# A change to a kernel

A Trainium2 kernel in raw Bass. Each change is traced through the code before it is run; then its result is given, and at the end why.

## The inputs

From the reference program:

~~~python
kernel_name = 'mk_flamingo_gated_d1_seqx_r8_630d84'
~~~

The reference program's inputs, by name, type and shape:

~~~text
x: float32 [32, 64, 256]
ctx_2048: float32 [32, 64, 256]
mask_BxS2_bk0: bool [32, 64]
g_xattn: float32 [1]
g_ffn: float32 [1]
L0_ffn_router_w: float32 [256, 8]
L0_ffn_gate_w: float32 [8, 256, 512]
L0_ffn_up_w: float32 [8, 256, 512]
L0_ffn_down_w: float32 [8, 512, 256]
~~~

## The kernel

This version passes the check below. Parts that the changes do not touch are left out, as marked.

~~~python
from contextlib import ExitStack
import concourse.bass as bass
from concourse import mybir
from concourse.alu_op_type import AluOpType as ALU
F32 = mybir.dt.float32
F32R = mybir.dt.float32r
BF16 = mybir.dt.bfloat16
F16 = mybir.dt.float16
I32 = mybir.dt.int32
ACT = mybir.ActivationFunctionType
AX = mybir.AxisListType
P = 128
NEG = -1e30
EPS = 1e-5
ROUND = 1.5 * 2.0 ** 30
class Steps:
    def __init__(self, engine, sem):
        self.engine, self.sem, self.n = engine, sem, 0
    def mark(self, instruction):
        instruction.then_inc(self.sem, 1)
        self.n += 1
        return self.n
    def met(self, step):
        self.engine.wait_ge(self.sem, step)
    def done(self, instruction):
        self.met(self.mark(instruction))
def wait(engine, sem, value):
    if value > 0:
        engine.wait_ge(sem, value)
def gated_block(nc, x, ctx, ctx_t, mask, gates_in, router_w, gate_w, up_w, down_w, out):
    B, S, D = x.shape
    E, _, I = gate_w.shape
    TOK = B * S
    T = TOK // P
    PAIRS = T // 2
    KD, KI = D // P, I // P
    CAP = 2 * P + 32
    NB = 3
    ROWS = (P, P, CAP - 2 * P)
    BASE = NB * E
    OVER = 14
    SL = BASE + OVER
    FAR = 2048
    EARLY = 4
    T1 = 2 * EARLY
    X0, RS, NBIAS, ROWW = E, E + D, E + D + 1, E + D + 2
    COLS = D + 2
    PARTS = 3
    WM = KD * I
    RING, RAW, RC, XR = 3, 2, 3, 4
    WX = NB * P
    C0, CW, C1, SW = 0, P, P + 2 * E, 2 * P + 2 * E
# ... lines 53 to 57 left out
    table = nc.dram_tensor("rows_by_token", [TOK, COLS], F32).ap()
    table_v = table.rearrange("(t p) c -> p t c", p=P)
    gate_table = nc.dram_tensor("gate_by_token", [TOK, 1], F32).ap()
    gate_table_v = gate_table.rearrange("(t p) c -> p (t c)", p=P)
    def rows_on(w, e):
        return w[bass.ds(e, 1), :, :].rearrange("a (k p) n -> p (a k) n", p=P)
    with ExitStack() as stack:
        def sb(name, shape, dt=F32):
            return stack.enter_context(nc.sbuf_tensor(name, shape, dt))
        def pb(name, on, shape=(P, 512)):
            return on.enter_context(nc.psum_tensor(name, list(shape), F32))
        def sem(name):
            return stack.enter_context(nc.semaphore(name))
        def sems(*names):
            return [sem(n) for n in names]
# ... lines 73 to 75 left out
        ident = sb("ident", [P, P])
# ... lines 77 to 94 left out
        ctxT = sb("ctxT", [P, RC, KD, SW])
        nxc = sb("nxc", [P, 2, 2, D])
        xcT = sb("xcT", [P, KD, 2 * P])
        probs = sb("probs", [P, 2, P])
        probsT = sb("probsT", [P, 2, P])
        of = nxc[:, 0, 0, :]
# ... lines 101 to 185 left out
        ps_s = [pb(f"ps_s{n}", one) for n in range(2)]
        ps_p = pb("ps_p", one)
        ps_r = [pb(f"ps_r{n}", one) for n in range(2)]
        ps_w = pb("ps_w", one)
# ... lines 190 to 192 left out
        pf_g = [pb(f"pf_g{n}", stack) for n in range(2)]
        pf_u = [pb(f"pf_u{n}", stack) for n in range(2)]
        pf_y = pb("pf_y", stack, (P, 2, 512))
        def first_T(b):
            bank = (pf_y[:, 0, :], pf_y[:, 1, :], pf_x[:, 0, :])[b]
            return bank[:, 0:KD * P].rearrange("p (k t) -> p k t", k=KD)[:, :, 0:ROWS[b]]
        def down_to(e, b):
            if e + 1 == E:
                return (pf_y[:, 0, 0:D], pf_x[:, 0, 0:D], pf_y[:, 1, 0:D])[b]
            return pf_y[:, b // 2, (b % 2) * D:(b % 2 + 1) * D]
        x_in = [sem(f"x_in{k}") for k in range(PAIRS)]
        ctx_in = [sem(f"ctx_in{k}") for k in range(PAIRS)]
        ctxT_in = [sem(f"ctxT_in{k}") for k in range(PAIRS)]
# ... lines 206 to 215 left out
        (stats1_ready, rstd1_ready, nxc_ready, xT_done, xcT_ready, cw_done, cw_ready, scores_done,
         xw_ready, negmax_ready, exp_done, rec_ready, cs_ready, pT_done, pT_ready, readout_done, x2_done) = sems(
            "stats1_ready", "rstd1_ready", "nxc_ready", "xT_done", "xcT_ready", "cw_done", "cw_ready",
            "scores_done", "xw_ready", "negmax_ready", "exp_done", "rec_ready", "cs_ready", "pT_done", "pT_ready", "readout_done", "x2_done")
        last_exp, last_pT, last_pTr = sems("last_exp", "last_pT", "last_pTr")
        (mean2_done, rstd2_ready, z_ready, expz_done, rows_ready, onehot_ready, cum_ready, rank_done, near_ready,
# ... lines 222 to 237 left out
        def overflow_tiles(engine):
            engine.wait_ge(used_ready, 1)
            return engine.value_load(tiles_used[0:1, 0:1], min_val=0, max_val=OVER)
        def overflow(engine, used, before, body):
            with engine.If(used > 0):
                before()
                body(0)
                for j in range(1, OVER):
                    with engine.If(used > j):
                        body(j)
        @block.sync
        def _(sp):
            def load_x(k):
                sp.dma_start(row[:, 2 * k:2 * k + 2, X0:X0 + D], x_v[:, 2 * k:2 * k + 2, :]).then_inc(x_in[k], 16)
            def load_ctxT(k):
                wait(sp, scores_done, k - RC + 1)
                wait(sp, cw_done, k - RC + 1)
                for t, c in enumerate((C0, C1)):
                    sp.dma_start(ctxT[:, k % RC, :, c:c + P], ctx_t[k, :, :, t, :]).then_inc(ctxT_in[k], 16)
            def load_ctx(k):
                wait(sp, readout_done, 2 * (k - RC + 1))
                sp.dma_start(ctx_sb[:, k % RC, :, E:E + D], ctx_v[:, 2 * k:2 * k + 2, :]).then_inc(ctx_in[k], 16)
            def load_expert(e, which=(0, 1, 2)):
                for m in which:
                    wait(sp, wlo_ready, 3 * (e - RAW) + m + 1)
                    to = w_raw[:, e % RAW, m, :].rearrange("p (k n) -> p k n", k=(KD, KD, KI)[m])
                    sp.dma_start(to, rows_on((gate_w, up_w, down_w)[m], e)).then_inc(w_in[e % RAW][m], 16)
            def store_rows(n, t0, t1):
                sp.wait_ge(rows_ready, n + 1)
                sp.dma_start(table_v[:, t0:t1, :], row[:, t0:t1, X0:X0 + COLS]).then_inc(row_out[n], 16)
            load_x(0)
            load_ctxT(0)
            load_x(1)
            load_ctxT(1)
            load_ctx(0)
            load_x(2)
            load_ctx(1)
            load_ctxT(2)
            load_x(3)
            load_ctx(2)
            load_x(4)
            for k in range(RC, PAIRS):
                load_ctxT(k)
                if k + 2 < PAIRS:
                    load_x(k + 2)
                load_ctx(k)
            load_expert(0)
            store_rows(0, 0, T1)
            load_expert(1, (0,))
            store_rows(1, T1, T - 2)
            store_rows(2, T - 2, T)
            load_expert(1, (1,))
            sp.wait_ge(gathered[0][NB - 1], 16)
            load_expert(1, (2,))
            for e in range(RAW, E):
                load_expert(e)
            def first():
                sp.wait_ge(gates_split, 1)
                sp.dma_start(gate_table_v, gate[:, :], allow_slow_non_contiguous=True).then_inc(o_gates, 16)
                sp.wait_ge(o_expert, 1)
                sp.wait_ge(wlo_ready, 3 * E)
            def over_tile(j):
                e = sp.value_load(tile_expert[0:1, j:j + 1], min_val=0, max_val=E - 1)
                wait(sp, o_down, j)
                for m in range(3):
                    to = ow[:, m, :].rearrange("p (k n) -> p k n", k=(KD, KD, KI)[m])
                    sp.dma_start(to, rows_on((gate_w, up_w, down_w)[m], e)).then_inc(o_w, 16)
            overflow(sp, overflow_tiles(sp), first, over_tile)
            for s in range(2):
                sp.wait_ge(stored[s], 16 * NB * (E // 2))
        @block.gpsimd
        def _(pool):
            steps = Steps(pool, pool_steps)
            loose = dict(allow_small_or_imprecise_dtypes=True)
            pool.memset(ones_b[:, :], 1.0).then_inc(warm_ready, 1)
            pool.memset(ident[:, :], 0.0)
            pool.memset(pick[:, :, :], 0.0)
            pool.memset(ones_f[:, :], 1.0)
            pool.memset(bias[:, :], 0.0)
            pool.memset(any2[:, :], 0.0)
            steps.done(pool.memset(minus_half[:, :], -0.5))
            pool.affine_select(out=ident[:, :], in_=ident[:, :], compare_op=ALU.not_equal, fill=1.0,
                               base=0, pattern=[[-1, P]], channel_multiplier=1)
            halves = pick[:, :, :].rearrange("p k (b s) -> p k b s", b=2)
# ... lines 322 to 336 left out
            def rstd1(k):
                pool.wait_ge(stats1_ready, k + 1)
                wait(pool, exp_done, k - 3)
                wait(pool, rstd1_ready, k - 3)
                steps.done(pool.tensor_scalar(ve1[:, k % 4, :], mv1[:, k % 4, :, 1], EPS, None, ALU.add))
                pool.tensor_tensor(rs1[:, k % 4, :], ve1[:, k % 4, :], minus_half[:, 0:2], ALU.pow).then_inc(rstd1_ready, 1)
            def weights(k):
                if k == 0:
                    pool.wait_ge(coef_ready, 1)
                pool.wait_ge(rec_ready, k + 1)
                wait(pool, x2_done, 2 * (k - 1))
                pool.tensor_tensor(cs[:, k % 2, :], rec[:, k % 2, :], coef_x[:, 2 * k:2 * k + 2],
                                   ALU.mult).then_inc(cs_ready, 1)
            def rstd2(n, t0, t1):
                pool.wait_ge(mean2_done, t1 // 2)
                steps.done(pool.tensor_scalar(ve2[:, t0:t1], mv2[:, t0:t1, 1], EPS, None, ALU.add))
                pool.tensor_tensor(row[:, t0:t1, RS], ve2[:, t0:t1], minus_half[:, t0:t1], ALU.pow).then_inc(rstd2_ready, 1)
# ... lines 354 to 389 left out
            def gather(e):
                if e >= XR:
                    pool.wait_ge(y_ready, NB * (e - XR + 1))
                for b in range(NB):
                    n, at = ROWS[b], NB * e + b
                    pool.indirect_dma_start(
                        xg[0:n, e % XR, b, :], None, table,
                        bass.IndirectOffsetOnAxis(ap=slot_idx[0:n, at:at + 1], axis=0),
                        bounds_check=TOK - 1, oob_is_err=False).then_inc(gathered[e % XR][b], 16)
            def scatter(e):
                for b in range(NB):
                    n, at = ROWS[b], NB * e + b
                    pool.wait_ge(y_ready, NB * e + b + 1)
                    pool.indirect_dma_start(
                        out_v, bass.IndirectOffsetOnAxis(ap=slot_idx[0:n, at:at + 1], axis=0),
                        yo[0:n, e % 2, b, :], None, bounds_check=TOK - 1,
                        oob_is_err=False).then_inc(stored[e % 2], 16)
            for e in range(XR):
                gather(e)
            used = overflow_tiles(pool)
            for e in range(E - 1):
                scatter(e)
                if e + XR < E:
                    gather(e + XR)
            def first():
                pool.wait_ge(o_gates, 16)
                pool.wait_ge(o_idx, 1)
            def over_tile(j):
                at = slot_idx[:, BASE + j:BASE + j + 1]
                wait(pool, o_y, j)
                pool.indirect_dma_start(
                    ox[:, :], None, table, bass.IndirectOffsetOnAxis(ap=at, axis=0),
                    bounds_check=TOK - 1, oob_is_err=False).then_inc(o_x, 16)
                pool.indirect_dma_start(
# ... lines 424 to 427 left out
                    out_v, bass.IndirectOffsetOnAxis(ap=at, axis=0),
                    oy[:, :], None, bounds_check=TOK - 1, oob_is_err=False).then_inc(o_out, 16)
                pool.wait_ge(o_out, 16 * (j + 1))
            overflow(pool, used, first, over_tile)
            scatter(E - 1)
        @block.scalar
        def _(act):
            act_steps_done = Steps(act, act_steps).done
            act.dma_start(router[:, :, :], router_w.rearrange("(k p) e -> p k e", p=P)).then_inc(router_in, 16)
            act.dma_start(mask_sb[:, :], mask).then_inc(mask_in, 16)
            act.dma_start(gates[:, :], gates_in.partition_broadcast(P)).then_inc(gates_in_sem, 16)
            def centred(k):
                act.wait_ge(stats1_ready, k + 1)
                wait(act, xT_done, k - 1)
                for t in range(2):
                    i = act.activation(nxc[:, k % 2, t, :], row[:, 2 * k + t, X0:X0 + D], ACT.Identity,
                                       bias=mv1[:, k % 4, t, 0:1], scale=-1.0)
                i.then_inc(nxc_ready, 1)
            def evacuate_x(k):
                act.wait_ge(xT_done, k + 1)
                act.activation(xcT[:, :, :], ps_x[:, :, :], ACT.Copy, scale=-1.0 / D ** 0.5).then_inc(xcT_ready, 1)
            def context_logits(k):
                act.wait_ge(cw_done, k + 1)
                wait(act, readout_done, 2 * (k - RC + 1))
                act.activation(ctx_sb[:, k % RC, :, 0:E], ps_w[:, 0:2 * E].rearrange("p (t e) -> p t e", t=2),
                               ACT.Copy).then_inc(cw_ready, 1)
            def exponent(k):
                act.wait_ge(negmax_ready, k + 1)
                wait(act, pT_done, k)
                wait(act, x2_done, 2 * (k - 1))
                for t in range(2):
                    i = act.activation(probs[:, t, :], ps_s[k % 2][:, t * C1:t * C1 + P], ACT.Exp,
                                       bias=nmax[:, k % 2, t:t + 1], scale=rs1[:, k % 4, t:t + 1],
                                       accum_out=rsum[:, k % 2, t:t + 1])
                    if t == 0 and k + 1 == PAIRS:
                        i.then_inc(last_exp, 1)
                i.then_inc(exp_done, 1)
            def x_logits(k):
                act.activation(row[:, 2 * k:2 * k + 2, 0:E], ps_s[k % 2][:, CW:C1].rearrange("p (t e) -> p t e", t=2),
                               ACT.Copy, scale=D ** 0.5).then_inc(xw_ready, 1)
            def evacuate_p(k):
                act.wait_ge(pT_done, k + 1)
                wait(act, readout_done, 2 * k)
                act.activation(probsT[:, :, :], ps_p[:, 0:2 * P].rearrange("p (t m) -> p t m", t=2),
                               ACT.Copy).then_inc(pT_ready, 1)
            def evacuate_last_p():
                act.wait_ge(last_pT, 1)
                wait(act, readout_done, 2 * (PAIRS - 1))
                act.activation(probsT[:, 0, :], ps_p[:, 0:P], ACT.Copy).then_inc(last_pTr, 1)
                act.wait_ge(pT_done, PAIRS)
                act.activation(probsT[:, 1, :], ps_w[:, 0:P], ACT.Copy).then_inc(pT_ready, 1)
            def exp_logits(n, t0, t1):
                act.wait_ge(z_ready, n + 1)
                act.activation(sig[:, t0:t1, :], z[:, t0:t1, :], ACT.Exp).then_inc(expz_done, 1)
            def exp_last():
                act.wait_ge(rstd2_ready, 3)
                for t in (T - 2, T - 1):
                    i = act.activation(sig[:, t, :], row[:, t, 0:E], ACT.Exp, scale=row[:, t, RS:RS + 1])
                i.then_inc(expz_done, 1)
            def early_rows():
                act.wait_ge(near_ready, 1)
                for q in range(2):
                    t0, t1 = q * T1 // 2, (q + 1) * T1 // 2
                    for t in range(t0, t1):
                        i = act.activation(apart[:, t, :], iota_p[:, :], ACT.Square, bias=minus_b[:, t:t + 1])
                    act_steps_done(i)
                    act.activation(b_hot[:, t0:t1, :], apart[:, t0:t1, :], ACT.Relu, bias=1.0,
                                   scale=-1.0).then_inc(bhot_ready, 1)
            centred(0)
            act.wait_ge(gates_in_sem, 16)
            act.activation(tanhs[:, :], gates[:, :], ACT.Tanh).then_inc(tanh_ready, 1)
            evacuate_x(0)
            centred(1)
            context_logits(0)
            for k in range(PAIRS):
                exponent(k)
                if k + 1 == PAIRS:
                    evacuate_last_p()
                x_logits(k)
                if k + 1 < PAIRS:
                    evacuate_x(k + 1)
                    context_logits(k + 1)
                if k + 1 < PAIRS:
                    evacuate_p(k)
                if k == EARLY + 1:
                    exp_logits(0, 0, T1)
                if k + 2 < PAIRS:
                    centred(k + 2)
            def split_hi(e, m):
                act.wait_ge(w_in[e % RAW][m], 16 * (e // RAW + 1))
                wait(act, down_done, 2 * (e - RING + 1))
                act.activation(w_hi[:, e % RING, m, :], w_raw[:, e % RAW, m, :], ACT.Copy).then_inc(whi_ready, 1)
            def normalised(e, b):
                act.wait_ge(gathered[e % XR][b], 16 * (e // XR + 1))
                if b == 0 and e > 0:
                    act.wait_ge(fxT_done, NB + e - 1)
                r = xg[:, e % XR, b, :]
                i = act.activation(fx[:, b, :], r[:, 0:D], ACT.Identity, bias=r[:, D + 1:D + 2], scale=r[:, D:D + 1])
                i.then_inc(fx_ready, 1)
            def first_hi(b):
                act.wait_ge(fxT_done, b + 1)
                to = slice(b * P, b * P + ROWS[b])
                act.activation(fxT_hi[:, :, to], first_T(b), ACT.Copy).then_inc(xhi_ready, 1)
            def x_hi(e):
                act.wait_ge(fxT_done, NB + e)
                act.activation(fxT_hi[:, :, :], pf_x[:, :, 0:CAP], ACT.Copy).then_inc(xhi_ready, 1)
            def silu(n):
                act.wait_ge(g_done, n + 1)
                wait(act, h_ready, n - 1)
                act.activation(sl[:, n % 2, :], pf_g[n % 2][:, 0:CAP], ACT.Silu).then_inc(silu_done, 1)
            def h_hi(n):
                act.wait_ge(h_ready, n + 1)
                act.activation(hT_hi[:, n % KI, 0:CAP], h[:, n % 2, :], ACT.Copy).then_inc(hhi_ready, 1)
            split_hi(0, 0)
            split_hi(0, 1)
# ... lines 543 to 547 left out
            act.wait_ge(bhot_ready, 2)
            act.activation(b_hot_b[:, :, :], b_hot[:, :, :], ACT.Copy).then_inc(bhot_copied, 1)
            split_hi(0, 2)
            for b in range(NB):
                normalised(0, b)
                first_hi(b)
            def evacuate_y(e):
                act.wait_ge(down_done, 2 * e + 2)
                wait(act, back_done, e)
                act.activation(yT[:, :, :], pf_y[:, :, 0:CAP], ACT.Copy).then_inc(yT_ready, 1)
            for e in range(E):
                more = e + 1 < E
# ... lines 560 to 572 left out
            def over_tile(j):
                act.wait_ge(o_fxT, j + 1)
                act.activation(ofT[:, :, :], pf_x[:, :, 0:P], ACT.Copy).then_inc(o_xT, 1)
                act.wait_ge(o_gu, j + 1)
                act.activation(oh_[:, :], pf_g[0][:, :], ACT.Silu).then_inc(o_silu, 1)
                act.wait_ge(o_hT, j + 1)
                act.activation(ohT[:, :, :], pf_g[1][:, :].rearrange("p (k t) -> p k t", k=KI),
                               ACT.Copy).then_inc(o_hT_ready, 1)
            overflow(act, overflow_tiles(act), lambda: None, over_tile)
        @block.vector
        def _(dve):
            steps = Steps(dve, dve_steps)
            done, mark, met = steps.done, steps.mark, steps.met
            def stats1(k):
                dve.wait_ge(x_in[k], 16)
                wait(dve, stats1_ready, k - 1)
                for t in range(2):
                    i = mark(dve.bn_stats(bn1[:, k % 2, t, :], row[:, 2 * k + t, X0:X0 + D]))
                met(i)
                wait(dve, nxc_ready, k - 3)
                wait(dve, rstd1_ready, k - 3)
                dve.bn_aggr(mv1[:, k % 4, 0, :], bn1[:, k % 2, 0, :])
                dve.bn_aggr(mv1[:, k % 4, 1, :], bn1[:, k % 2, 1, :]).then_inc(stats1_ready, 1)
            def maximum(k):
                dve.wait_ge(scores_done, k + 1)
                done(dve.tensor_reduce(rmax[:, :], ps_s[k % 2][:, 0:2 * C1].rearrange("p (t m) -> p t m", t=2)[:, :, 0:P],
                                       axis=AX.X, op=ALU.max))
                dve.wait_ge(rstd1_ready, k + 1)
                wait(dve, exp_done, k - 1)
                dve.scalar_tensor_tensor(nmax[:, k % 2, :], rmax[:, :], -1.0, rs1[:, k % 4, :], ALU.mult,
                                         ALU.mult).then_inc(negmax_ready, 1)
            def inverse(k):
                dve.wait_ge(exp_done, k + 1)
                wait(dve, cs_ready, k - 1)
                dve.reciprocal(rec[:, k % 2, :], rsum[:, k % 2, :]).then_inc(rec_ready, 1)
            def second(k, t):
                dve.wait_ge(xw_ready, k + 1)
                dve.wait_ge(cs_ready, k + 1)
                dve.wait_ge(readout_done, 2 * k + t + 1)
                q = row[:, 2 * k + t, 0:E + D]
                dve.scalar_tensor_tensor(q, ps_r[t][:, 0:E + D], cs[:, k % 2, t:t + 1], q, ALU.mult,
                                         ALU.add).then_inc(x2_done, 1)
            def stats2(k, t):
                dve.wait_ge(x2_done, 2 * k + t + 1)
                wait(dve, mean2_done, k - 1)
                return mark(dve.bn_stats(bn2[:, k % 2, t, :], row[:, 2 * k + t, X0:X0 + D]))
            def mean2(k, stats):
                met(stats)
                for t in range(2):
                    i = dve.bn_aggr(mv2[:, 2 * k + t, :], bn2[:, k % 2, t, :])
                i.then_inc(mean2_done, 1)
            def logits(n, t0, t1):
                dve.wait_ge(rstd2_ready, n + 1)
                dve.tensor_tensor(z[:, t0:t1, :], row[:, t0:t1, 0:E],
                                  row[:, t0:t1, RS:RS + 1].to_broadcast([P, t1 - t0, E]), ALU.mult).then_inc(z_ready, 1)
            def offsets(n, t0, t1):
                dve.wait_ge(rstd2_ready, n + 1)
                dve.wait_ge(mean2_done, t1 // 2)
                dve.scalar_tensor_tensor(row[:, t0:t1, NBIAS], mv2[:, t0:t1, 0], -1.0, row[:, t0:t1, RS],
                                         ALU.mult, ALU.mult).then_inc(rows_ready, 1)
            tokens = lambda v, t0, t1: v[:, t0:t1].unsqueeze(2).to_broadcast([P, t1 - t0, E])
            twice = lambda v, t0, t1: v[:, t0:t1].unsqueeze(2).to_broadcast([P, t1 - t0, 2])
            def in_pairs(v, t0, t1, n):
                return v.rearrange("p (m a) -> p m a", a=2).unsqueeze(1).to_broadcast([P, t1 - t0, n // 2, 2])
            def by_token(v, t0, t1, n):
                return v[:, t0:t1, :].unsqueeze(2).to_broadcast([P, t1 - t0, n // 2, 2])
            def of_pairs(v):
                return v.rearrange("p t (m a) -> p t m a", a=2)
            def smallest(t0, t1):
                at = slice(t0, t1)
                done(dve.tensor_reduce(worst[:, at], sig[:, at, :], axis=AX.X, op=ALU.min))
                done(dve.tensor_scalar(worst[:, at], worst[:, at], 1.0, None, ALU.add))
                return mark(dve.scalar_tensor_tensor(route[:, at, :], sig[:, at, :], 1.0, tokens(worst, t0, t1),
                                                     ALU.add, ALU.is_equal))
            def among(t0, t1):
                in_row = lambda v: v.rearrange("p t e -> p (t e)")
                return mark(dve.tensor_tensor_scan(in_row(among_e[:, t0:t1, :]), in_row(restart[:, 0:t1 - t0, :]),
                                                   in_row(route[:, t0:t1, :]), 0.0, ALU.mult, ALU.add))
            def chosen(n, t0, t1):
                dve.scalar_tensor_tensor(onehot[n][:, :, :].rearrange("p e t -> p t e"), among_e[:, t0:t1, :], 1.0,
                                         route[:, t0:t1, :], ALU.is_equal, ALU.mult).then_inc(onehot_ready, 1)
# ... lines 654 to 666 left out
            def keys(t0, t1):
                return mark(dve.tensor_scalar(key2[:, t0:t1, :], twice(near, t0, t1), -ROUND, 1.0 / P, ALU.add, ALU.mult))
            def rows_hot(t0, t1):
                dve.tensor_tensor(of_pairs(b_hot[:, t0:t1, :]), in_pairs(iota_n[:, :], t0, t1, P),
                                  by_token(minus_b2, t0, t1, P), ALU.is_equal)
            def blocks_hot(t0, t1):
                return mark(dve.tensor_tensor(of_pairs(a_hot[:, t0:t1, :]),
                                              in_pairs(iota_a[:, :, :].rearrange("p e b -> p (e b)"), t0, t1, BASE),
                                              by_token(key2, t0, t1, BASE), ALU.is_equal))
            def blocks_valued(t0, t1):
                at = slice(t0, t1)
                dve.tensor_tensor(of_pairs(a_val[:, at, :]), of_pairs(a_hot[:, at, :]),
                                  by_token(token2, t0, t1, BASE), ALU.mult).then_inc(hot_ready, 1)
            stats1(0)
            dve.wait_ge(const_ready, 1)
            dve.wait_ge(mask_in, 16)
            done(dve.tensor_reduce(any_f[:, :], mask_sb[:, :].rearrange("b (t m) -> b t m", t=2), axis=AX.X, op=ALU.max))
            for t, c in enumerate((C0, C1)):
                i = dve.tensor_scalar(bias[0:2 * PAIRS, c:c + P], mask_sb[:, t * P:(t + 1) * P], any_f[:, t:t + 1], -NEG,
                                      ALU.subtract, ALU.mult)
            i.then_inc(bias_ready, 1)
            dve.tensor_copy(any2[0:2 * PAIRS, :], any_f[:, :]).then_inc(any_ready, 1)
            dve.wait_ge(wsum_done, 1)
            for r in range(RC):
                i = dve.scalar_tensor_tensor(ctxT[:, r, :, CW:C1], ps_b[:, 0:2 * E].unsqueeze(1).to_broadcast([P, KD, 2 * E]),
                                             1.0 / D, router[:, :, :], ALU.mult, ALU.subtract)
            i.then_inc(wt_ready, 1)
            stats1(1)
            dve.wait_ge(valid_done, 1)
            dve.wait_ge(tanh_ready, 1)
            dve.tensor_scalar(coef_x[:, :], ps_r[0][:, 0:T], tanhs[:, 0:1], None, ALU.mult).then_inc(coef_ready, 1)
            stats1(2)
            for k in range(PAIRS):
                maximum(k)
                if k == EARLY + 2:
                    dve.wait_ge(tables_ready, 1)
                    dve.wait_ge(expz_done, 1)
                    eq_at = smallest(0, T1)
                if k > 0:
                    for t in range(2):
                        second(k - 1, t)
                    for t in range(2):
                        last = stats2(k - 1, t)
                inverse(k)
                if k > 0:
                    mean2(k - 1, last)
                if k + 3 < PAIRS:
                    stats1(k + 3)
                if k == EARLY + 1:
                    logits(0, 0, T1)
# ... lines 717 to 764 left out
            def split_lo(e, m):
                dve.wait_ge(whi_ready, 3 * e + m + 1)
                s = e % RING
                dve.tensor_tensor(w_lo[:, s, m, :], w_raw[:, e % RAW, m, :], w_hi[:, s, m, :].bitcast(F32),
                                  ALU.subtract).then_inc(wlo_ready, 1)
            def first_lo(b):
                dve.wait_ge(xhi_ready, b + 1)
                to = slice(b * P, b * P + ROWS[b])
                dve.tensor_tensor(fxT_lo[:, :, to], first_T(b), fxT_hi[:, :, to].bitcast(F32),
                                  ALU.subtract).then_inc(xlo_ready, 1)
            def x_lo(e):
                dve.wait_ge(xhi_ready, NB + e)
                dve.tensor_tensor(fxT_lo[:, :, :], pf_x[:, :, 0:CAP], fxT_hi[:, :, :].bitcast(F32),
                                  ALU.subtract).then_inc(xlo_ready, 1)
            def product(n):
                dve.wait_ge(silu_done, n + 1)
                dve.wait_ge(u_done, n + 1)
                wait(dve, hhi_ready, n - 1)
                dve.tensor_tensor(h[:, n % 2, :], sl[:, n % 2, :], pf_u[n % 2][:, 0:CAP], ALU.mult).then_inc(h_ready, 1)
            def h_lo(n):
                dve.wait_ge(hhi_ready, n + 1)
                dve.tensor_tensor(hT_lo[:, n % KI, 0:CAP], h[:, n % 2, :], hT_hi[:, n % KI, 0:CAP].bitcast(F32),
                                  ALU.subtract).then_inc(hlo_ready, 1)
            def output(e, b):
                if e + 1 == E:
                    dve.wait_ge(down_done, 2 * e + b + 1)
                else:
                    dve.wait_ge(back_done, e + 1)
                if b == 0:
                    wait(dve, stored[e % 2], 16 * NB * (e // 2))
                n, r = ROWS[b], xg[:, e % XR, b, :]
                g = slot_gate[0:n, NB * e + b:NB * e + b + 1]
                dve.scalar_tensor_tensor(yo[0:n, e % 2, b, :], down_to(e, b)[0:n, :], g, r[0:n, 0:D],
                                         ALU.mult, ALU.add).then_inc(y_ready, 1)
# ... lines 799 to 833 left out
            def first():
                i = mark(dve.tensor_tensor(past[:, :, :], iota_t[:, :].unsqueeze(2).to_broadcast([1, OVER, E]),
                                           tend[0:1, :].unsqueeze(1).to_broadcast([1, OVER, E]), ALU.is_ge))
                j = mark(dve.tensor_tensor(tstart[:, :], tend[:, :], ntile[:, :], ALU.subtract))
                met(i)
                done(dve.tensor_reduce(past_n[:, :], past[:, :, :], axis=AX.X, op=ALU.add))
                dve.tensor_scalar(tile_expert[:, :], past_n[:, :], float(E - 1), None, ALU.min).then_inc(o_expert, 1)
                met(j)
                done(dve.scalar_tensor_tensor(shift[:, :], tstart[:, :], float(P), shift0[:, :], ALU.mult, ALU.add))
                for per_expert, per_token in ((shift, shift_t), (first0, first_t)):
                    for n, (t0, t1) in enumerate(parts):
                        done(dve.tensor_tensor(own[n][:, :, :], onehot[n][:, :, :],
                                               per_expert[:, :].unsqueeze(2).to_broadcast([P, E, t1 - t0]), ALU.mult))
                        done(dve.tensor_reduce(per_token[:, t0:t1], own[n][:, :, :].rearrange("p e t -> p t e"),
                                               axis=AX.X, op=ALU.add))
                done(dve.tensor_scalar(key[:, :], near[:, :], ROUND, None, ALU.subtract))
                i = mark(dve.tensor_tensor(first_t[:, :], pos[:, :], first_t[:, :], ALU.is_ge))
                done(dve.tensor_tensor(key_o[:, :], key[:, :], shift_t[:, :], ALU.add))
                met(i)
                done(dve.scalar_tensor_tensor(key_o[:, :], key_o[:, :], float(P), first_t[:, :], ALU.add, ALU.mult))
                for t in range(T):
                    for n, part in enumerate((in_tile[:, 0:1], tile_at[:, t:t + 1])):
                        i = dve.tensor_scalar(o_val[:, t, n, :], iota_o[:, :], key_o[:, t:t + 1], part,
                                              ALU.is_equal, ALU.mult)
                    i.then_inc(o_hot, 1)
                dve.wait_ge(o_slots, 1)
                done(dve.tensor_scalar(past_t[:, :], pf_g[0][:, 0:OVER], float(TOK), None, ALU.add))
                dve.tensor_tensor(slot_idx[:, BASE:SL], past_t[:, :], pf_g[0][:, OVER:2 * OVER], ALU.add).then_inc(o_idx, 1)
            def over_tile(j):
                dve.wait_ge(o_x, 32 * (j + 1))
                dve.tensor_scalar(of[:, :], ox[:, 0:D], ox[:, D:D + 1], ox[:, D + 1:D + 2],
                                  ALU.mult, ALU.add).then_inc(o_fx, 1)
                dve.wait_ge(o_silu, j + 1)
                dve.tensor_tensor(oh_[:, :], oh_[:, :], pf_u[0][:, :], ALU.mult).then_inc(o_h, 1)
                dve.wait_ge(o_down, j + 1)
                wait(dve, o_out, 16 * j)
                dve.scalar_tensor_tensor(oy[:, :], pf_y[:, 0, 0:D], og[:, 0:1], ox[:, 0:D],
                                         ALU.mult, ALU.add).then_inc(o_y, 1)
            overflow(dve, overflow_tiles(dve), first, over_tile)
        @block.tensor
        def _(pe):
            def transpose_x(k):
                pe.wait_ge(nxc_ready, k + 1)
                wait(pe, xcT_ready, k)
                for t in range(2):
                    for d in range(KD):
                        i = pe.transpose(ps_x[:, d, t * P:(t + 1) * P], nxc[:, k % 2, t, d * P:(d + 1) * P], ident[:, :])
                i.then_inc(xT_done, 1)
            def context_logits(k):
                pe.wait_ge(ctxT_in[k], 32)
                wait(pe, cw_ready, k)
                for t, c in enumerate((C0, C1)):
                    for d in range(KD):
                        i = pe.matmul(ps_w[:, t * E:(t + 1) * E], ctxT[:, k % RC, d, c:c + P],
                                      ctxT[:, k % RC, d, CW:CW + E], start=(d == 0), stop=(d == KD - 1))
                i.then_inc(cw_done, 1)
            def scores(k):
                wait(pe, exp_done, k - 1)
                wait(pe, xw_ready, k - 1)
                if k == 0:
                    pe.wait_ge(bias_ready, 1)
                pe.matmul(ps_s[k % 2][:, 0:SW], pick[:, k, :], bias[:, 0:SW], start=True, stop=False, skip_group_check=True)
                pe.wait_ge(xcT_ready, k + 1)
                for t in range(2):
                    at = slice(t * (P + E), (t + 1) * (P + E))
                    for d in range(KD):
                        i = pe.matmul(ps_s[k % 2][:, at], xcT[:, d, t * P:(t + 1) * P], ctxT[:, k % RC, d, at],
                                      start=False, stop=(t == 1 and d == KD - 1), skip_group_check=True)
                i.then_inc(scores_done, 1)
            def transpose_p(k):
                pe.wait_ge(exp_done, k + 1)
                wait(pe, pT_ready, k)
                for t in range(2):
                    i = pe.transpose(ps_p[:, t * P:(t + 1) * P], probs[:, t, :], ident[:, :])
                i.then_inc(pT_done, 1)
            def transpose_last_p():
                pe.wait_ge(last_exp, 1)
                pe.wait_ge(pT_ready, PAIRS - 1)
                pe.transpose(ps_p[:, 0:P], probs[:, 0, :], ident[:, :]).then_inc(last_pT, 1)
                pe.wait_ge(exp_done, PAIRS)
                pe.wait_ge(cw_ready, PAIRS)
                pe.transpose(ps_w[:, 0:P], probs[:, 1, :], ident[:, :]).then_inc(pT_done, 1)
            def readout(k):
                pe.wait_ge(ctx_in[k], 16)
                pe.wait_ge(cw_ready, k + 1)
                if k == 0:
                    pe.wait_ge(coef_ready, 1)
                for t in range(2):
                    if t == 0 and k + 1 == PAIRS:
                        pe.wait_ge(last_pTr, 1)
                    else:
                        pe.wait_ge(pT_ready, k + 1)
                    wait(pe, x2_done, 2 * k - 1 + t)
                    pe.matmul(ps_r[t][:, 0:E + D], probsT[:, t, :], ctx_sb[:, k % RC, t, :], start=True,
                              stop=True).then_inc(readout_done, 1)
            def busy(bank, n):
                for t in range(n):
                    pe.matmul(bank.rearrange("p (a m) -> p a m", a=4), ones_b[:, :],
                              ones_b[:, :].unsqueeze(1).to_broadcast([P, 4, P]), start=True, stop=True)
            pe.wait_ge(warm_ready, 1)
            busy(ps_s[1][:, :], 7)
            pe.wait_ge(const_ready, 1)
            pe.wait_ge(router_in, 16)
            for d in range(KD):
                i = pe.matmul(ps_b[:, 0:2 * E], ones_f[:, :], router[:, d, :], start=(d == 0), stop=(d == KD - 1))
            i.then_inc(wsum_done, 1)
            busy(ps_s[1][:, :], 3)
            transpose_x(0)
            pe.wait_ge(any_ready, 1)
            for k in range(PAIRS):
                i = pe.matmul(ps_r[0][:, 2 * k:2 * k + 2], pick[:, k, :], any2[:, :], start=True, stop=True)
            i.then_inc(valid_done, 1)
            busy(ps_s[1][:, :], 2)
            pe.wait_ge(wt_ready, 1)
            pe.wait_ge(ctxT_in[0], 32)
            scores(0)
            transpose_x(1)
            context_logits(0)
            context_logits(1)
            transpose_p(0)
            for k in range(1, PAIRS - 1):
                scores(k)
                readout(k - 1)
                transpose_x(k + 1)
                context_logits(k + 1)
                transpose_p(k)
            flat = lambda v: v[:, :, :].rearrange("p e t -> p (e t)")
            rest = T - T1
            early, late = ps_b[:, 0:E * T1], ps_x[:, 0, 0:E * rest]
            by_tile = late.rearrange("p (e t) -> p e t", t=rest)
            def early_ranks():
                pe.wait_ge(tables_ready, 1)
                pe.wait_ge(cum_ready, 1)
                pe.matmul(early, ones_b[:, :], far_b[:, :].unsqueeze(2).to_broadcast([P, E, T1]), start=True, stop=False)
                pe.matmul(early, ones_b[:, :], flat(upto), start=False, stop=False)
                pe.matmul(early, later_b[:, :], flat(onehot[0]), start=False, stop=True).then_inc(rank_done, 1)
            def base_of_late_ranks():
                pe.wait_ge(xcT_ready, PAIRS)
                pe.matmul(late, ones_b[:, :], far_b[:, :].unsqueeze(2).to_broadcast([P, E, rest]), start=True, stop=False,
                          skip_group_check=True)
                pe.matmul(late, ones_b[:, :], upto[:, :, T1 - 1:T1].to_broadcast([P, E, rest]), start=False, stop=False,
                          skip_group_check=True)
            def late_ranks():
                pe.wait_ge(onehot_ready, 2)
                for t in range(1, rest):
                    pe.matmul(by_tile[:, :, t:rest], ones_b[:, :],
                              onehot[1][:, :, t - 1:t].to_broadcast([P, E, rest - t]), start=False, stop=False,
                              skip_group_check=True)
                pe.matmul(late, tri_b[:, :], flat(onehot[1]), start=False, stop=True,
                          skip_group_check=True).then_inc(rank_done, 1)
            def early_slots():
                pe.wait_ge(hot_ready, 1)
                for t in range(T1):
                    pe.wait_ge(bhot_ready, 2 * t // T1 + 1)
                    pe.matmul(ps_b[:, 0:BASE], b_hot[:, t, :], a_val[:, t, :], start=(t == 0), stop=False)
            def late_slots():
                pe.wait_ge(hot_ready, 2)
                for t in range(T1, T):
                    i = pe.matmul(ps_b[:, 0:BASE], b_hot[:, t, :], a_val[:, t, :], start=False, stop=(t == T - 1))
                i.then_inc(slots_done, 1)
            def slot_gates():
                pe.wait_ge(gates_hot, 1)
                pe.wait_ge(bhot_copied, 1)
                for t in range(T):
                    i = pe.matmul(ps_r[1][:, 0:PARTS * BASE], b_hot_b[:, t, :],
                                  a_gate[:, t, :, :].rearrange("p a c -> p (a c)"), start=(t == 0), stop=(t == T - 1))
                i.then_inc(gates_done, 1)
            def all_totals():
                totals = ps_r[1][:, PARTS * BASE:PARTS * BASE + E]
                pe.matmul(totals, ones_b[:, :], upto[:, :, T1 - 1], start=True, stop=False)
                for t in range(rest):
                    i = pe.matmul(totals, ones_b[:, :], onehot[1][:, :, t], start=False, stop=(t == rest - 1))
                i.then_inc(total_done, 1)
            scores(PAIRS - 1)
            readout(PAIRS - 2)
            early_ranks()
            base_of_late_ranks()
            transpose_last_p()
            readout(PAIRS - 1)
            busy(pf_g[1][:, :], 20)
            late_ranks()
            busy(pf_g[1][:, :], 4)
            early_slots()
            busy(pf_g[1][:, :], 3)
            late_slots()
            all_totals()
            busy(pf_g[1][:, :], 10)
            slot_gates()
            busy(pf_g[1][:, :], 8)
            def first_x_t(b):
                pe.wait_ge(fx_ready, b + 1)
                bank = (pf_y[:, 0, :], pf_y[:, 1, :], pf_x[:, 0, :])[b]
                for k in range(KD):
                    i = pe.transpose(bank[:, k * P:(k + 1) * P], fx[:, b, k * P:(k + 1) * P], ident[:, :])
                i.then_inc(fxT_done, 1)
            def x_t(e):
                pe.wait_ge(xlo_ready, NB + e - 1)
                for b in range(NB):
                    pe.wait_ge(fx_ready, NB * e + b + 1)
                    for k in range(KD):
                        i = pe.transpose(pf_x[:, k, b * P:(b + 1) * P], fx[:, b, k * P:(k + 1) * P], ident[:, :])
                i.then_inc(fxT_done, 1)
            def half(bank, e, m, c, ready):
                for k in range(KD):
                    at = slice(k * I + c * P, k * I + (c + 1) * P)
                    hi, lo = w_hi[:, e % RING, m, at], w_lo[:, e % RING, m, at]
                    pe.matmul(bank[:, 0:CAP], hi, fxT_hi[:, k, :], start=(k == 0), stop=False)
                    pe.matmul(bank[:, 0:CAP], lo, fxT_hi[:, k, :], start=False, stop=False)
                    i = pe.matmul(bank[:, 0:CAP], hi, fxT_lo[:, k, :], start=False, stop=(k == KD - 1))
                i.then_inc(ready, 1)
# ... lines 1044 to 1056 left out
            def back(e):
                pe.wait_ge(yT_ready, e + 1)
                for b in range(NB):
                    for d in range(KD):
                        i = pe.transpose(down_to(e, b)[0:ROWS[b], d * P:(d + 1) * P],
                                         yT[:, d, b * P:b * P + ROWS[b]], ident[:, :])
                i.then_inc(back_done, 1)
            def last_down():
# ... lines 1065 to 1070 left out
                        pe.wait_ge(hlo_ready, KI * e + k + 1)
                        at = slice(k * D, (k + 1) * D)
                        hi, lo = w_hi[:, e % RING, 2, at], w_lo[:, e % RING, 2, at]
                        pe.matmul(y, hT_hi[:, k, t], hi, start=(k == 0), stop=False)
                        pe.matmul(y, hT_hi[:, k, t], lo, start=False, stop=False)
                        i = pe.matmul(y, hT_lo[:, k, t], hi, start=False, stop=(k == KI - 1))
                    i.then_inc(down_done, 1)
            for b in range(NB):
                first_x_t(b)
                busy(pf_g[1][:, :], 2)
            for e in range(E):
                pe.wait_ge(xlo_ready, NB + e)
                for c in range(KI):
                    n = KI * e + c
                    wait(pe, h_ready, n - 1)
                    if c == 0:
                        pe.wait_ge(wlo_ready, 3 * e + 1)
                    half(pf_g[n % 2], e, 0, c, g_done)
                    if n == 1:
                        pe.wait_ge(used_ready, 1)
# ... lines 1091 to 1100 left out
            def first():
                pe.wait_ge(h_ready, KI * E)
                for t in range(T):
                    pe.wait_ge(o_hot, t + 1)
                    i = pe.matmul(pf_g[0][:, 0:2 * OVER], b_hot_b[:, t, :], o_val[:, t, :, :].rearrange("p a c -> p (a c)"),
                                  start=(t == 0), stop=(t == T - 1))
                i.then_inc(o_slots, 1)
            def over_tile(j):
                pe.wait_ge(o_fx, j + 1)
                for k in range(KD):
                    i = pe.transpose(pf_x[:, k, 0:P], of[:, k * P:(k + 1) * P], ident[:, :])
                i.then_inc(o_fxT, 1)
                pe.wait_ge(o_xT, j + 1)
# ... lines 1114 to 1117 left out
                else:
                    pe.wait_ge(o_y, j)
                for m, bank in ((0, pf_g[0]), (1, pf_u[0])):
                    for k in range(KD):
                        i = pe.matmul(bank[:, :], ofT[:, k, :], ow[:, m, k * I:(k + 1) * I],
# ... lines 1123 to 1125 left out
                for k in range(KI):
                    i = pe.transpose(pf_g[1][:, k * P:(k + 1) * P], oh_[:, k * P:(k + 1) * P], ident[:, :])
                i.then_inc(o_hT, 1)
                pe.wait_ge(o_hT_ready, j + 1)
# ... lines 1130 to 1134 left out
_INS = ["x", "ctx_2048", "mask_BxS2_bk0", "g_xattn", "g_ffn", "L0_ffn_router_w", "L0_ffn_gate_w",
        "L0_ffn_up_w", "L0_ffn_down_w"]
def kernel(**inputs):
# ... lines 1138 to 1161 left out
    for name, v in laid_out.items():
        v = np.ascontiguousarray(v)
        arrays[f"in_{name}"] = v
        args.append(nc.dram_tensor(f"in_{name}", v.shape, mybir.dt.from_np(v.dtype), kind="ExternalInput").ap())
    out = nc.dram_tensor("out", given["x"].shape, F32, kind="ExternalOutput").ap()
# ... lines 1167 to 1170 left out
~~~

## The check

Each version is built for the chip and then run in the instruction-level simulator with its race detector on. The run must end, and the outputs must be finite and agree with the reference within bounds. A version can fail by a data race, a semaphore race, a deadlock, NaN or inf, wrong values, a read of memory that it has not written, or a refusal by the build. The simulator fills memory that was never written with NaN and refuses most reads of bytes that still belong to an earlier tile. The race detector takes semaphore waits and drains, with what follows from them, as order. Queue order serves between TensorE's matmuls and transposes, except in the row-tile case below; on another engine it does not order a compute instruction's write after an earlier compute instruction's read, whatever the distance. It also counts as data races, when nothing orders them, two engines on one PSUM bank and 32-partition quadrant, reads included; two matmuls from different row tiles of one tiling mode into one bank and quadrant; and two Pool instructions in which different Q7 cores both read or both write the same 16 partitions, the cores being counted from each operand's start partition. A wait on an engine's compute instruction covers its earlier compute instructions. Most reads of SBUF or PSUM bytes last written under another tensor's name are refused, padding included.

## Change 1, to the kernel above

~~~diff
--- before.py
+++ after.py
@@ -266,11 +266,10 @@
                 sp.wait_ge(rows_ready, n + 1)
                 sp.dma_start(table_v[:, t0:t1, :], row[:, t0:t1, X0:X0 + COLS]).then_inc(row_out[n], 16)
             load_x(0)
-            load_ctxT(0)
             load_x(1)
             load_ctxT(1)
+            load_x(2)
             load_ctx(0)
-            load_x(2)
             load_ctx(1)
             load_ctxT(2)
             load_x(3)
@@ -283,10 +282,9 @@
                 load_ctx(k)
             load_expert(0)
             store_rows(0, 0, T1)
-            load_expert(1, (0,))
             store_rows(1, T1, T - 2)
             store_rows(2, T - 2, T)
-            load_expert(1, (1,))
+            load_expert(1, (0, 1))
             sp.wait_ge(gathered[0][NB - 1], 16)
             load_expert(1, (2,))
             for e in range(RAW, E):
@@ -411,6 +409,7 @@
                 scatter(e)
                 if e + XR < E:
                     gather(e + XR)
+                pool.drain()
             def first():
                 pool.wait_ge(o_gates, 16)
                 pool.wait_ge(o_idx, 1)
@@ -434,6 +433,8 @@
         def _(act):
             act_steps_done = Steps(act, act_steps).done
             act.dma_start(router[:, :, :], router_w.rearrange("(k p) e -> p k e", p=P)).then_inc(router_in, 16)
+            for t, c in enumerate((C0, C1)):
+                act.dma_start(ctxT[:, 0, :, c:c + P], ctx_t[0, :, :, t, :]).then_inc(ctxT_in[0], 16)
             act.dma_start(mask_sb[:, :], mask).then_inc(mask_in, 16)
             act.dma_start(gates[:, :], gates_in.partition_broadcast(P)).then_inc(gates_in_sem, 16)
             def centred(k):
@@ -475,7 +476,7 @@
                 wait(act, readout_done, 2 * (PAIRS - 1))
                 act.activation(probsT[:, 0, :], ps_p[:, 0:P], ACT.Copy).then_inc(last_pTr, 1)
                 act.wait_ge(pT_done, PAIRS)
-                act.activation(probsT[:, 1, :], ps_w[:, 0:P], ACT.Copy).then_inc(pT_ready, 1)
+                act.activation(probsT[:, 1, :], ps_s[PAIRS % 2][:, 0:P], ACT.Copy).then_inc(pT_ready, 1)
             def exp_logits(n, t0, t1):
                 act.wait_ge(z_ready, n + 1)
                 act.activation(sig[:, t0:t1, :], z[:, t0:t1, :], ACT.Exp).then_inc(expz_done, 1)
@@ -498,15 +499,15 @@
             act.activation(tanhs[:, :], gates[:, :], ACT.Tanh).then_inc(tanh_ready, 1)
             evacuate_x(0)
             centred(1)
-            context_logits(0)
             for k in range(PAIRS):
                 exponent(k)
                 if k + 1 == PAIRS:
+                    context_logits(k)
                     evacuate_last_p()
                 x_logits(k)
                 if k + 1 < PAIRS:
                     evacuate_x(k + 1)
-                    context_logits(k + 1)
+                    context_logits(k)
                 if k + 1 < PAIRS:
                     evacuate_p(k)
                 if k == EARLY + 1:
@@ -695,9 +696,10 @@
             dve.wait_ge(valid_done, 1)
             dve.wait_ge(tanh_ready, 1)
             dve.tensor_scalar(coef_x[:, :], ps_r[0][:, 0:T], tanhs[:, 0:1], None, ALU.mult).then_inc(coef_ready, 1)
-            stats1(2)
             for k in range(PAIRS):
                 maximum(k)
+                if k == 0:
+                    stats1(2)
                 if k == EARLY + 2:
                     dve.wait_ge(tables_ready, 1)
                     dve.wait_ge(expz_done, 1)
@@ -911,8 +913,8 @@
                 pe.wait_ge(pT_ready, PAIRS - 1)
                 pe.transpose(ps_p[:, 0:P], probs[:, 0, :], ident[:, :]).then_inc(last_pT, 1)
                 pe.wait_ge(exp_done, PAIRS)
-                pe.wait_ge(cw_ready, PAIRS)
-                pe.transpose(ps_w[:, 0:P], probs[:, 1, :], ident[:, :]).then_inc(pT_done, 1)
+                pe.wait_ge(xw_ready, PAIRS - 1)
+                pe.transpose(ps_s[PAIRS % 2][:, 0:P], probs[:, 1, :], ident[:, :]).then_inc(pT_done, 1)
             def readout(k):
                 pe.wait_ge(ctx_in[k], 16)
                 pe.wait_ge(cw_ready, k + 1)
@@ -931,31 +933,30 @@
                     pe.matmul(bank.rearrange("p (a m) -> p a m", a=4), ones_b[:, :],
                               ones_b[:, :].unsqueeze(1).to_broadcast([P, 4, P]), start=True, stop=True)
             pe.wait_ge(warm_ready, 1)
-            busy(ps_s[1][:, :], 7)
+            busy(ps_s[1][:, :], 9)
             pe.wait_ge(const_ready, 1)
             pe.wait_ge(router_in, 16)
             for d in range(KD):
                 i = pe.matmul(ps_b[:, 0:2 * E], ones_f[:, :], router[:, d, :], start=(d == 0), stop=(d == KD - 1))
             i.then_inc(wsum_done, 1)
-            busy(ps_s[1][:, :], 3)
             transpose_x(0)
             pe.wait_ge(any_ready, 1)
             for k in range(PAIRS):
                 i = pe.matmul(ps_r[0][:, 2 * k:2 * k + 2], pick[:, k, :], any2[:, :], start=True, stop=True)
             i.then_inc(valid_done, 1)
-            busy(ps_s[1][:, :], 2)
             pe.wait_ge(wt_ready, 1)
             pe.wait_ge(ctxT_in[0], 32)
             scores(0)
             transpose_x(1)
             context_logits(0)
-            context_logits(1)
+            busy(ps_s[1][:, :], 3)
             transpose_p(0)
+            busy(ps_s[1][:, :], 2)
             for k in range(1, PAIRS - 1):
                 scores(k)
                 readout(k - 1)
                 transpose_x(k + 1)
-                context_logits(k + 1)
+                context_logits(k)
                 transpose_p(k)
             flat = lambda v: v[:, :, :].rearrange("p e t -> p (e t)")
             rest = T - T1
@@ -1008,13 +1009,14 @@
             readout(PAIRS - 2)
             early_ranks()
             base_of_late_ranks()
+            context_logits(PAIRS - 1)
             transpose_last_p()
             readout(PAIRS - 1)
             busy(pf_g[1][:, :], 20)
             late_ranks()
             busy(pf_g[1][:, :], 4)
             early_slots()
-            busy(pf_g[1][:, :], 3)
+            busy(pf_g[1][:, :], 2)
             late_slots()
             all_totals()
             busy(pf_g[1][:, :], 10)
@@ -1077,7 +1079,7 @@
                     i.then_inc(down_done, 1)
             for b in range(NB):
                 first_x_t(b)
-                busy(pf_g[1][:, :], 2)
+                busy(pf_g[1][:, :], (6, 4, 3)[b])
             for e in range(E):
                 pe.wait_ge(xlo_ready, NB + e)
                 for c in range(KI):
~~~

### Trace

1. The hunks in order.
   - SP prologue: `load_ctxT(0)` leaves SP, and `load_x(2)` moves before `load_ctx(0)`. Touches ctxT slot 0, row, `x_in[2]`.
   - SP: expert 1's matrix 0 load moves behind `store_rows(1..2)`. Touches w_raw slot 1.
   - Pool: `pool.drain()` after each scatter/gather trip.
   - ACT: two DMAs into ctxT slot 0, each +16 on `ctxT_in[0]`.
   - ACT `evacuate_last_p`: second half is read from `ps_s[PAIRS % 2]` instead of ps_w.
   - ACT loop: `context_logits(k)` one trip later; the last one comes before `evacuate_last_p`.
   - DVE: `stats1(2)` moves behind `maximum(0)`.
   - PE `transpose_last_p`: bank `ps_s[PAIRS % 2]`, wait `xw_ready >= PAIRS-1` instead of `cw_ready >= PAIRS`.
   - PE prologue: busy counts change, `context_logits(1)` is removed, and busy goes around `transpose_p(0)` on ps_s[1].
   - PE loop: `context_logits(k)` replaces `context_logits(k + 1)`; the last one follows `base_of_late_ranks()`. Later busy counts change on pf_g[1].

2. ctxT slot 0 load. SP's `load_ctxT(0)` had waits on `0 - RC + 1 = -2`, which `wait` drops, so nothing is lost. ACT issues the same two destinations, columns 0:P and C1:C1+P, each adding 16, total 32. PE waits `ctxT_in[0]` at 32, the full sum. DVE writes CW:C1 of the slot, columns disjoint from both DMAs. Sound. ACT may issue a plain HWDGE DMA.

3. SP order. `load_expert(1, (0, 1))` has wait values 3*(1-2)+m+1, that is -2 and -1, both dropped. The stores wait on `rows_ready`, which depends on DVE and Pool work, not on expert 1's weights. ACT's split of expert 1 comes after its `normalised(0, b)` calls. No cycle appears. `load_x(2)` waits on nothing.

4. Pool drain. It waits for the engine's earlier work; that scatter and gather have their own waits on `y_ready`, already passed when the drain is reached. It increments nothing.

5. DVE `stats1(2)`. Does `maximum(0)` need it? It waits `scores_done >= 1` and `rstd1_ready >= 1`; these come from pair 0 only: `stats1(0)`, `rstd1(0)`, `centred(0)`, `transpose_x(0)`, `evacuate_x(0)`, `scores(0)`. ACT's `centred(2)` comes at the end of trip 0, after `exponent(0)`, which needs `negmax_ready >= 1` from `maximum(0)`. Then DVE runs stats1(2). `stats1(3)` comes later in trip 0, so the order of the `stats1_ready` counts stays 1, 2, 3, 4. No deadlock.

6. Cross-engine order of the context logits. PE trip k: scores(k), readout(k-1), transpose_x(k+1), context_logits(k), transpose_p(k). readout(k-1) waits `cw_ready >= k`, given by ACT's context_logits(k-1) in its trip k-1. ACT trip k: exponent(k), x_logits(k), evacuate_x(k+1), context_logits(k) waiting `cw_done >= k+1`, evacuate_p(k).
   - k=0: PE issues transpose_x(1), context_logits(0), transpose_p(0); ACT follows the same order.
   - k=3: PE context_logits(3) waits `cw_ready >= 3`, ACT's from trip 2. ACT's waits `readout_done >= 2`, from readout(0) in PE trip 1.
   - SP's `load_ctxT(3)` waits `cw_done >= 1` and `scores_done >= 1`, both reached before PE trip 3.
   - Last: ACT trip PAIRS-1 runs context_logits(PAIRS-1) after its exponent; PE reaches its own after readout(PAIRS-2), early ranks and `xcT_ready >= PAIRS`, given in ACT trip PAIRS-2. The producer of `cum_ready` is left out; the printed lines show no new dependence.

   The counts agree, and no cycle is seen.

7. Who holds PE back until ctxT slot k has landed before `scores(k)`? The reading line is `i = pe.matmul(ps_s[k % 2][:, at], xcT[...], ctxT[:, k % RC, d, at], ...)`. The waits inside `scores` are `exp_done >= k-1`, `xw_ready >= k-1`, `bias_ready` for k=0 only, and `xcT_ready >= k+1`. None is `ctxT_in`. The only printed PE waits on `ctxT_in` are `pe.wait_ge(ctxT_in[0], 32)` ahead of scores(0) and `pe.wait_ge(ctxT_in[k], 32)` in `context_logits(k)`.
   - Before the change, the prologue ran context_logits(1) ahead of scores(1), and trip k ran context_logits(k+1) ahead of scores(k+1). Every slot was thus awaited.
   - After it, k=1: PE has awaited `ctxT_in[0]` only. scores(1) reads slot 1, columns 0:P+E, then P+E:2P+2E, while context_logits(1), which awaits `ctxT_in[1]`, stands three calls later.

8. Can a transitive path supply that order? For k=1 the needed waits are `xcT_ready >= 2`, going back through evacuate_x(1), `xT_done`, `nxc_ready`, `stats1_ready`, `x_in[1]`. The `x_in[1]` DMA is issued from SP before `load_ctxT(1)`, so its count shows nothing of that load: the Trainium skill's DMA page states that completion is not FIFO per issuing engine and that only the full semaphore count shows that the data landed. `exp_done` goes back through `negmax_ready` and `scores_done` of pair 0. `wt_ready` covers DVE's writes in CW:C1, not the DMA columns. readout's `ctx_in` concerns ctx_sb. No path contains `ctxT_in[1]`.
   - k=3: SP writes slot 0 after `scores_done >= 1` and `cw_done >= 1`, counts that order earlier reads before the write. scores(3) against that write has nothing: PE has awaited `ctxT_in[0]`, `[1]`, `[2]` only.
   - k=PAIRS-1: scores(PAIRS-1) comes before the moved context_logits(PAIRS-1), the same gap.

   Pair 1, pair 3 and pair PAIRS-1 each have an unordered DMA write against PE read in SBUF.

9. Would the missing wait instead show first as unwritten bytes? SP issues `load_ctxT(1)` third and fourth, early, while scores(1) follows a long chain through pair 0. The data has probably landed, so values would be right on most schedules. The missing order holds on any timing.

10. New bank of the last transpose. `ps_s[PAIRS % 2]` is the bank of pair PAIRS-2, not of PAIRS-1. Its readers are maximum(PAIRS-2), covered through that pair's exponent by `exp_done >= PAIRS`; the Exp itself, likewise; and x_logits(PAIRS-2), covered by `xw_ready >= PAIRS-1`. DVE's last maximum and ACT's last x_logits use the other bank. ACT reads after `pT_done >= PAIRS`. Clean.

11. busy on ps_s[1] after context_logits(0) and after transpose_p(0): no other engine has touched that bank before scores(1), and scores(1) opens with `start=True`. The same-queue order of TensorE suffices. ps_w readers are ordered by `cw_ready`; the busy calls on pf_g[1] precede its first FFN use.

12. Forecast: the certain fault is the lost `ctxT_in[k]` wait ahead of `scores(k)`, first met at k=1. It should be reported as a data race on ctxT between SP's DMA and the PE matmul. Unwritten reads are only a possible timing-dependent form, and no build refusal or deadlock was found in the printed lines.

Verdict before the run: it fails with a data race (chance of passing: 4 in 100).

### Result

The version failed with a data race.

~~~text
RaceCondition: Single-core race (core 0)
READ(ctxT) without proper synchronization with prior op WRITE(ctxT) that updates ctxT_in1 to 16, but this READ only waited on ctxT_in1 >= 0. The prior op is SDMA packets on HWDGE queue of SP (qSPDynamicHW) engines 0,1,2,3,4,5,6,7,8,9,10,11,12,13,14,15 (#2 on engine 0).
Prior Instruction I-54 :  SP DMACopy out=[dt.float32@ctxT_set+544:[[1632, 128], [272, 2], [1, 128]]] in=[dt.float32@in_ctx_t_set+65536:[[256, 256], [1, 1], [1, 128]]] queue=qSPDynamicHW mode=Copy oob_is_err=True cce_op=AluOpType.bypass single_packet=False ant_dge_precooked=False  update:S[ctxT_in1]+=16
Current Instruction I-2613 :  PE Matmult wait:S[xcT_ready]>=2 out=[dt.float32@ps_s1_set:[[512, 128], [1, 136]]] in=[dt.float32@ctxT_set+544:[[1632, 128], [1, 136]], dt.float32@xcT_set:[[512, 128], [1, 128]]] start_tensor_calc=False stop_tensor_calc=False tile_size=(128, 128) tile_position=(0, 0) 
~~~

## Trying a fix

Step 7 found this fault. `I-2613` is the first data matmul of `scores(1)`, holding only `xcT_ready` >= 2; `I-54` is `load_ctxT(1)`'s first DMA, raising `ctxT_in1` to 16. `scores(k)` must itself wait for 32, both DMAs, for every pair, including the last.

~~~diff
--- before.py
+++ after.py
@@ -896,4 +896,5 @@
                     pe.wait_ge(bias_ready, 1)
                 pe.matmul(ps_s[k % 2][:, 0:SW], pick[:, k, :], bias[:, 0:SW], start=True, stop=False, skip_group_check=True)
+                pe.wait_ge(ctxT_in[k], 32)
                 pe.wait_ge(xcT_ready, k + 1)
                 for t in range(2):
~~~

Both halves have landed before either score matmul reads the slot, while the context logits stay one pair later. The new wait could only deadlock through `load_ctxT(k)`, which needs `scores_done` and `cw_done` at k - 2; PE has issued those, and `load_ctx(k - 1)` ahead of it needs only readouts already issued. The relocated last transpose and left-out `cum_ready` code remain the risk of a hidden second fault, a small one. Chance of passing: 90 in 100.

The patched version passed the check.

The run confirms that one full-count wait in `scores` closes the race for every pair, and the feared second fault did not show; the patched version was not run on a chip. This is a cure: only the unsafe early read of ctxT is given up, and the change otherwise stays. The older waits, in `context_logits` and ahead of `scores(0)`, are now redundant on PE's queue. Removing them is another possible edit.

## Why change 1 failed

Before the change, `context_logits(k)` ran before `scores(k)` for every k above 0, so its wait on `ctxT_in[k]` protected the score matmuls as well.

The message reports a read that waited on `ctxT_in1` >= 0 only. The deciding rule, from the Trainium skill's DMA page, is that of the counts on a DMA's own semaphore only the full one shows that its data has landed; here PE had waited for none. A chip is exposed too: PE could read stale or partial data. Wrong output there is not run.

The trace in hindsight. The forecast was right. Step 7 decided it, and step 8 ruled out a path through `xcT_ready`. Step 3's "ACT's split of expert 1 comes after its `normalised(0, b)` calls" names a split whose calls stand in left-out ACT lines. It fits the order in which `split_lo` counts `whi_ready`, and the fault does not hang on it. The patched version keeps the moved last transpose, the drain, the ACT-issued slot 0 load and the later `stats1(2)`, so steps 2, 4, 5 and 10 are borne out under this check.

To carry over. When a call that contains a DMA wait is moved later on an engine's queue, list every other reader of that buffer on the same queue and check that each one's first read is still ordered after the DMA's full count, by a wait on that queue or by one on another engine whose later semaphore the queue awaits.
